# A change to a kernel

A Trainium2 kernel in raw Bass for eight cores. Each change is traced through the code before it is run; then its result is given, and at the end why.

## The inputs

From the reference program:

~~~python
kernel_name = 'mk_prb_d1_jaxref_1024_de68ec'
def setup_inputs(seed: int = 0):
    np.random.seed(seed)
    _w = jnp.asarray
    def _L0_attn_setup():
        import jax, jax.numpy as jnp
        import numpy as np
        DIM = 1024
        EPS = 1e-12
        def _rmsnorm(x, gamma):
            norm = jnp.sqrt(jnp.sum(x * x, axis=-1, keepdims=True))
            scale = jnp.asarray(np.sqrt(x.shape[-1]), x.dtype)
            return x / jnp.maximum(norm, EPS) * scale * gamma
        key = jax.random.key(seed)
        k1, k2, k3 = jax.random.split(key, 3)
        b, n, d = (2, 4096, DIM)
        x = jax.random.normal(k1, (b, n, d), dtype=jnp.float32)
        w_qkva = jax.random.normal(k2, (3 * d, d), dtype=jnp.float32) * (1.0 / np.sqrt(d))
        gamma = jnp.ones((d,), dtype=jnp.float32)
        return {'x': x, 'gamma': gamma, 'w_qkva': w_qkva}
    _L0_attn_in = _L0_attn_setup()
    def _L0_ffn_setup():
        import jax, jax.numpy as jnp
        import numpy as np
        LN_EPS = 1e-05
        def layernorm(x, g, b):
            mu = jnp.mean(x, axis=-1, keepdims=True)
            var = jnp.mean((x - mu) ** 2, axis=-1, keepdims=True)
            return (x - mu) * jax.lax.rsqrt(var + LN_EPS) * g + b
        def act_quant_fake(x):
            scale = 127.0 / jnp.clip(jnp.max(jnp.abs(x), axis=-1, keepdims=True), 1e-05)
            return jnp.clip(jnp.round(x * scale), -128.0, 127.0) / scale
        def weight_quant_fake(w):
            scale = 1.0 / jnp.clip(jnp.mean(jnp.abs(w)), 1e-05)
            return jnp.clip(jnp.round(w * scale), -1.0, 1.0) / scale
        def bitlinear(x, w, b):
            dqx = act_quant_fake(x)
            dqw = weight_quant_fake(w)
            return jnp.einsum('btd,hd->bth', dqx, dqw) + b
        key = jax.random.key(seed)
        ks = jax.random.split(key, 5)
        B, T, D, H = (8, 4096, 1024, 4096)
        return {'x': jax.random.normal(ks[0], (B, T, D), dtype=jnp.float32), 'ln1_g': jnp.ones((D,), jnp.float32), 'ln1_b': jnp.zeros((D,), jnp.float32), 'w1': jax.random.normal(ks[1], (H, D), dtype=jnp.float32) * (1.0 / np.sqrt(D)), 'b1': jax.random.normal(ks[2], (H,), dtype=jnp.float32) * 0.02, 'ln2_g': jnp.ones((H,), jnp.float32), 'ln2_b': jnp.zeros((H,), jnp.float32), 'w2': jax.random.normal(ks[3], (D, H), dtype=jnp.float32) * (1.0 / np.sqrt(H)), 'b2': jax.random.normal(ks[4], (D,), jnp.float32) * 0.02}
    _L0_ffn_in = _L0_ffn_setup()
    _d = {
        "L0_attn_x": _L0_attn_in["x"],
        "L0_attn_gamma": _L0_attn_in["gamma"],
        "L0_attn_w_qkva": _L0_attn_in["w_qkva"],
        "L0_ffn_ln1_g": _L0_ffn_in["ln1_g"],
        "L0_ffn_ln1_b": _L0_ffn_in["ln1_b"],
        "L0_ffn_w1": _L0_ffn_in["w1"],
        "L0_ffn_b1": _L0_ffn_in["b1"],
        "L0_ffn_ln2_g": _L0_ffn_in["ln2_g"],
        "L0_ffn_ln2_b": _L0_ffn_in["ln2_b"],
        "L0_ffn_w2": _L0_ffn_in["w2"],
        "L0_ffn_b2": _L0_ffn_in["b2"],
    }
    _x0 = _d["L0_attn_x"]
    _d["L0_attn_x"] = jax.random.normal(jax.random.fold_in(jax.random.key(seed), 1), (8, 4096, 1024), dtype=_x0.dtype)
    del _x0
    return _d
~~~

## The kernel

This version passes the check below. Parts that the changes do not touch are left out, as marked.

~~~python
import ml_dtypes
import numpy as np
from contextlib import ExitStack
import concourse.bass as bass
import concourse.mybir as mybir
from concourse.mybir import AluOpType as A, ActivationFunctionType as ACT
from concourse.bass_utils import run_bass_kernel_spmd
F32 = mybir.dt.float32
BF16 = mybir.dt.bfloat16
FP16 = mybir.dt.float16
FP8 = mybir.dt.float8e4
I32 = mybir.dt.int32
# ... lines 13 to 15 left out
D = 1024
H = 4096
NG = 8
NTL = 32
NSLOT = 64
# ... lines 21 to 50 left out
        return 7 + j * 13 // 32
    if j < 96:
        return 22 + (j - 32) * 24 // 64
    return 48 + (j - 96) * 15 // 32
# ... lines 55 to 64 stand in the diff
    return n if n < 4 else (n - 4) % 3
WQ_DVE = (0, 1, 3, 4, 6, 7, 9, 10, 12, 15, 16, 18, 21, 22)
WQ_ACT = (2, 5, 8, 11, 13, 14, 17, 19, 20, 23)
def build_program():
    nc = bass.Bass("TRN2", target_bir_lowering=False)
    x_h = nc.dram_tensor("x", [SEQ, D], F32, kind="ExternalInput").ap()
    wq_h = nc.dram_tensor("wq", [NWQ, 128, D], F32, kind="ExternalInput").ap()
    w1_h = nc.dram_tensor("w1", [32, 128, D], F32, kind="ExternalInput").ap()
    w2_h = nc.dram_tensor("w2", [32, 128, D], F32, kind="ExternalInput").ap()
    gam_h = nc.dram_tensor("gamma", [128, 8], F32, kind="ExternalInput").ap()
    b2_h = nc.dram_tensor("b2", [128, 8], F32, kind="ExternalInput").ap()
    g1_h = nc.dram_tensor("ln1g", [128, D], F32, kind="ExternalInput").ap()
# ... lines 77 to 84 left out
    with ExitStack() as outer:
        SEM = lambda name: outer.enter_context(nc.semaphore(name))
        SB = lambda *aa: outer.enter_context(nc.sbuf_tensor(*aa))
# ... lines 88 to 98 left out
        s_mmq = SEM("s_mmq")
# ... lines 100 to 108 left out
        s_wsgn = SEM("s_wsgn")
# ... lines 110 to 119 left out
        s_gel = SEM("s_gel")
        s_sq = SEM("s_sq")
        s_h1f = SEM("s_h1f")
# ... lines 123 to 125 left out
        s_d2 = SEM("s_d2")
        s_r2 = SEM("s_r2")
        s_q2 = SEM("s_q2")
        s_qt = [SEM(f"s_qt{c}") for c in range(4)]
        s_m2 = SEM("s_m2")
        s_t1 = SEM("s_t1")
        s_t2 = SEM("s_t2")
        s_t3 = SEM("s_t3")
        s_t4 = SEM("s_t4")
        s_sum = SEM("s_sum")
        s_ab = SEM("s_ab")
        s_bc = SEM("s_bc")
        s_be = SEM("s_be")
        s_ea = SEM("s_ea")
        s_eb = SEM("s_eb")
        s_of11 = SEM("s_of11")
        s_of12 = SEM("s_of12")
        s_of21 = SEM("s_of21")
        s_of22 = SEM("s_of22")
        s_acc11 = SEM("s_acc11")
        s_acc12 = SEM("s_acc12")
        s_acc21 = SEM("s_acc21")
        s_acc22 = SEM("s_acc22")
# ... lines 149 to 151 left out
        s_xo = [SEM(f"s_xo{r}") for r in range(4)]
        s_g2l = SEM("s_g2l")
# ... lines 154 to 156 left out
        W2T = W2F[:, :, :].bitcast(FP8).rearrange("p a (b e) -> p (a b) e", e=D)
        XB = SB("xb", [128, 3, D], F32)
        EAB = SB("eab", [128, D], F32)
# ... lines 160 to 169 left out
        SW = SB("sw", [128, 4], F32)
# ... lines 171 to 177 left out
        TA = SB("ta", [128, 16], F32)
# ... lines 179 to 183 left out
        ST_D2 = SB("st_d2", [128, 4], F32)
# ... lines 185 to 189 left out
        def ln1_scales(v, n):
            x_ready(v, n)
            if n >= 1:
                v.wait_ge(s_r1, 2 * n)
            else:
                v.wait_ge(s_wsgn, 46)
            v.scalar_tensor_tensor(U1[:, :], XS[x_slot(n)], ST_MU[:, n:n + 1], G1[:, :],
                                   A.subtract, A.mult).then_inc(s_l1x, 1)
            v.drain()
            v.scalar_tensor_tensor(U1[:, :], U1[:, :], ST_E[:, n:n + 1], BL1[:, :], A.mult, A.add)
            v.drain()
            v.reduce_max(TL[:, 0:1], U1[:, :], axis=AX, apply_absolute_value=True)
            v.drain()
            v.tensor_scalar(ST_M1[:, n:n + 1], TL[:, 0:1], 1e-5, 1.0 / 127.0, A.max, A.mult)
            v.drain()
            v.reciprocal(ST_S1[:, n:n + 1], ST_M1[:, n:n + 1])
            v.drain().then_inc(s_vd, 1)
# ... lines 207 to 211 left out
        def act_r1(sc, n):
            r = n % 2
            sc.wait_ge(s_vd, n + 1)
            if n >= 2:
                sc.wait_ge(s_xf[r], 16 * (n // 2))
            else:
                sc.wait_ge(s_tr, 31 + n)
            sc.activation(Q1H[:, r, :], U1[:, :], ACT.Identity, bias=CST[:, 2:3],
                          scale=ST_S1[:, n:n + 1]).then_inc(s_r1, 1)
            sc.activation(QX1[:, r, 1024:1152:32], ST_S1[:, n:n + 1].to_broadcast([128, 4]), ACT.Copy,
                          scale=SW[:, 0:1]).then_inc(s_r1, 1)
            sc.activation(ST_D1[:, n:n + 1], ST_M1[:, n:n + 1], ACT.Copy, scale=SW[:, 1:2]).then_inc(s_d1, 1)
# ... lines 224 to 229 left out
        with ExitStack() as stA:
            S = lambda *aa: stA.enter_context(nc.sbuf_tensor(*aa))
            WST = S("wst", [128, 4, D], F32)
            WQT = S("wqt", [128, NWQ, 8, 128], BF16)
# ... lines 234 to 240 left out
            GAM = S("gam", [128, 8], F32)
# ... lines 242 to 254 left out
            PS = [stA.enter_context(nc.psum_tensor(f"pa{b}", [128, 512], F32)) for b in range(6)]
# ... lines 256 to 259 left out
            def a_gpsimd(g):
                def wait_wq(K):
                    if K in WQ_DVE:
                        g.wait_ge(s_wqd, WQ_DVE.index(K) + 1)
                    else:
                        g.wait_ge(s_wqa, WQ_ACT.index(K) + 1)
# ... lines 266 to 279 left out
                def load_a(a):
                    if a < 8:
                        g.wait_ge(s_wsgn, a + 1)
# ... lines 283 to 287 left out
                for i in range(16):
                    load_a(8 + i)
                    g.wait_ge(s_wsgn, 8 + i + 1)
# ... lines 291 to 293 left out
                for m in range(24):
                    if m < 12:
                        g.wait_ge(s_wsgn, 32 + m + 1)
                    else:
                        g.wait_ge(s_wsgn, 32 + m + 4 + 1)
                    load_w(w2_h, m, m if m < 8 else m % 4)
                    if m == 17:
                        g.wait_ge(s_mmq, NSLOT - 8)
                        g.dma_start(G2[:, :], g2_h[:, :]).then_inc(s_g2l, 16)
# ... lines 303 to 307 left out
            def a_sync(sync):
                def load_x(m):
                    sync.dma_start(XS[m % 4], rows(x_h, m % NTL)).then_inc(s_xh[m % 4], 16)
# ... lines 311 to 334 left out
            def a_vector(v):
# ... lines 336 to 384 left out
                def norm(m):
# ... lines 386 to 389 left out
                    v.tensor_scalar(QX1[:, m % 2, 0:1024], XS[m % 4], CA[:, c:c + 1], CB[:, c:c + 1],
                                    A.mult, A.add).then_inc(s_xr, 1)
                def wq_item(K):
                    b = K % 16
                    v.wait_ge(s_wl[b], 16 * (K // 16 + 1))
                    v.tensor_tensor(
                        WQT[:, K, :, :], buf[b].rearrange("p (c e) -> p c e", c=8),
                        GAM[:, :].unsqueeze(2).to_broadcast([128, 8, 128]), A.mult).then_inc(s_wqd, 1)
                def round_item(j):
                    kind, w, c, b, loads, o = job(j)
                    v.wait_ge(s_wl[b], 16 * loads)
                    v.tensor_scalar(buf[b], buf[b], SW[:, 2 * w:2 * w + 1], MAGIC, A.mult, A.add).then_inc(s_wrnd, 1)
# ... lines 402 to 404 left out
                def mean_scale(w):
                    v.wait_ge(s_mean, w + 1)
                    v.tensor_scalar(SW[:, 2 * w + 1:2 * w + 2], PM[:, w:w + 1], 1.0 / (4096.0 * 1024.0), 1e-5,
                                    A.mult, A.max).then_inc(s_msc, 1)
# ... lines 409 to 420 left out
                for s in range(NSLOT):
# ... lines 422 to 433 left out
                    v.tensor_tensor_scan(KS[:, s % 2, :], AF[:, s % 2, :], PS[3 * (s % 2) + 1][:, :],
                                         STATE[:, j:j + 1], A.mult, A.add).then_inc(s_scan, 1)
                    v.drain()
                    v.wait_ge(s_mmq, s + 1)
                    v.tensor_tensor(AF[:, s % 2, :], PS[3 * (s % 2) + 2][:, :], KS[:, s % 2, :],
                                    A.mult).then_inc(s_mul, 1)
# ... lines 440 to 479 left out
            def a_scalar(sc):
# ... lines 481 to 496 left out
                def wq_act(K):
                    b = K % 16
                    sc.wait_ge(s_wl[b], 16 * (K // 16 + 1))
                    for c in range(8):
                        a = sc.activation(WQT[:, K, c, :], buf[b][:, 128 * c:128 * (c + 1)], ACT.Copy,
                                          scale=GAM[:, c:c + 1])
# ... lines 503 to 509 left out
                def sign_item(j):
# ... lines 511 to 516 left out
                    sc.activation(dst, buf[b], ACT.Sign, bias=CST[:, 1:2], saturate=False).then_inc(s_wsgn, 1)
# ... lines 518 to 554 left out
            def a_tensor(t):
# ... lines 556 to 567 left out
                for s in range(NSLOT):
# ... lines 569 to 587 left out
                    for q in range(3):
                        if i == 0:
                            if 3 * j + q in WQ_DVE:
                                t.wait_ge(s_wqd, WQ_DVE.index(3 * j + q) + 1)
                            else:
                                t.wait_ge(s_wqa, WQ_ACT.index(3 * j + q) + 1)
# ... lines 594 to 598 left out
                        for c in range(8):
                            mm = t.matmul(PS[3 * (s % 2) + q][:, :], WQT[:, 3 * j + q, c, :],
                                          XRF[:, i % 2, c, :], start=(c == 0), stop=(c == 7))
                        mm.then_inc((s_mma, s_mmk, s_mmq)[q], 1)
                        for m in turn.get(q, ()):
                            xr_t(m)
        with ExitStack() as stB:
# ... lines 606 to 613 stand in the diff
            U2 = S("u2", [128, H], F32)
            SQJ = S("sqj", [128, D], BF16)
            ATL = S("atl", [128, D], BF16)
            OF = S("of", [128, 512], F32)
            PP = [stB.enter_context(nc.psum_tensor(f"pp{b}", [128, 1024], F32)) for b in range(4)]
            EA = EAB[:, 0:512]
            EB = EAB[:, 512:1024]
            B11 = W2T[:, 0:KW, 0:512]
            B12 = W2T[:, 0:KW, 512:1024]
            B21 = W2T[:, KW:2 * KW, 0:512]
            B22 = W2T[:, KW:2 * KW, 512:1024]
            T1 = W2X[:, 0, :, :]
            T2 = W2X[:, 1, :, :]
            T3 = B12
            T4 = W2X[:, 2, :, :]
            A11 = QX2F[:, 0, 0:KW, :]
            A12 = QX2F[:, 0, KW:2 * KW, :]
            A21 = QX2F[:, 1, 0:KW, :]
            A22 = QX2F[:, 1, KW:2 * KW, :]
# ... lines 633 to 639 stand in the diff
            def b_gpsimd(g):
                def stored(n):
                    s = x_slot(n)
                    g.wait_ge(s_xo[s], 16 if n < 4 else 16 * ((n - 4) // 3 + 2))
                def add_store(n):
# ... lines 645 to 650 left out
                    g.tensor_tensor(XS[s], XS[s], ATL[:, :], A.add).then_inc(s_add, 1)
                    g.wait_ge(s_add, n + 1)
                    g.dma_start(rows(out_h, n), XS[s]).then_inc(s_xo[s], 16)
                def next_x(n):
                    s = x_slot(n)
                    stored(n - 3 if n >= 7 else n - 4)
                    g.dma_start(XS[s], rows(x_h, n)).then_inc(s_xl[s], 16)
                def rsd(n):
                    r = n % 2
                    g.wait_ge(s_var, n + 1)
                    g.tensor_tensor(RSD[:, r:r + 1], VAR[:, r:r + 1], EXPO[:, :], A.pow).then_inc(s_pow, 1)
                def accumulate(n, half, ready, src, done):
                    P = n // 2
# ... lines 664 to 717 stand in the diff
                        accumulate(2 * P, 1, s_of12, EA, s_acc12)
                        if b + 5 < NTL:
                            next_x(b + 5)
                    else:
                        accumulate(2 * P, 0, s_of11, OF[:, :], s_acc11)
                        accumulate(2 * P, 1, s_of12, EA, s_acc12)
                    accumulate(2 * P + 1, 0, s_of21, OF[:, :], s_acc21)
                    accumulate(2 * P + 1, 1, s_of22, EB, s_acc22)
                g.wait_ge(s_acc11, 16 * NP)
                g.wait_ge(s_acc12, 16 * NP)
                g.wait_ge(s_acc21, 16 * NP)
                g.wait_ge(s_acc22, 16 * NP)
            def b_sync(sync):
# ... lines 731 to 734 left out
                def sp_qx2(n):
                    P, t = divmod(n, 2)
                    for c in range(4):
                        sync.wait_ge(s_q2, 4 * n + c + 1)
# ... lines 739 to 744 stand in the diff
                            QX2F[:, t, 8 * c:8 * (c + 1), :],
                            QX2O[:, 1024 * c:1024 * (c + 1)]).then_inc(s_qt[c], 16)
                for r in range(2):
                    sync.wait_ge(s_ats[r], 16 * NG)
# ... lines 749 to 753 left out
                sync.wait_ge(s_wsgn, 64)
# ... lines 755 to 765 left out
            def b_vector(v):
                def head(n):
                    r = n % 2
                    v.wait_ge(s_sq, 4 * (n + 1))
                    v.tensor_reduce(TA[:, 0:2], GT[:, r, :, :], axis=AX, op=A.add)
                    v.drain()
                    v.tensor_scalar(TA[:, 2:4], TA[:, 0:2], 1.0 / 4096.0, None, A.mult)
                    v.drain()
                    v.scalar_tensor_tensor(TA[:, 4:5], TA[:, 2:3], TA[:, 2:3], TA[:, 3:4], A.mult, A.subtract,
                                           reverse1=True)
# ... lines 776 to 782 stand in the diff
                            v.wait_ge(s_ats[h], 16 * NG)
                    for c in range(4):
# ... lines 785 to 792 stand in the diff
                    v.tensor_scalar(TA[:, 5:6], VAR[:, r:r + 1], 0.5, None, A.mult)
                    v.drain()
                    v.wait_ge(s_pow, n + 1)
                    v.scalar_tensor_tensor(TA[:, 6:7], RSD[:, r:r + 1], TA[:, 5:6], RSD[:, r:r + 1], A.mult, A.mult)
                    v.drain()
                    v.scalar_tensor_tensor(TA[:, 9:10], TA[:, 6:7], 1.5, RSD[:, r:r + 1], A.subtract, A.mult,
# ... lines 799 to 802 left out
                    v.scalar_tensor_tensor(U2[:, :], U2[:, :], TA[:, 9:10], BL2[:, :], A.mult, A.add).then_inc(s_p2, 1)
                    v.drain()
                def scales(n):
                    r = n % 2
                    v.reduce_max(TA[:, 11:12], U2[:, :], axis=AX, apply_absolute_value=True)
                    v.drain()
                    if n >= 2:
                        v.wait_ge(s_d2, n - 1)
                    v.tensor_scalar(ST_M2[:, r:r + 1], TA[:, 11:12], 1e-5, 1.0 / 127.0, A.max, A.mult)
                    v.drain()
                    v.reciprocal(ST_S2[:, r:r + 1], ST_M2[:, r:r + 1])
                    v.drain().then_inc(s_vsc, 1)
                def quant2(n):
                    for c in range(4):
# ... lines 817 to 854 stand in the diff
                head(0)
# ... lines 856 to 862 stand in the diff
                affine(1)
                scales(1)
                ln1_scales(v, 4)
                quant2(1)
# ... lines 867 to 907 stand in the diff
                    g = 4 * n + c
                    P, i = divmod(g, 8)
                    u = 2 * ((base(P) + i // 2) % 2) + i % 2
# ... lines 911 to 919 stand in the diff
                    o = 4 * n + c
# ... lines 921 to 927 stand in the diff
                    square(n, c)
                def round2(n, c):
                    r = n % 2
                    sc.wait_ge(s_vsc, n + 1)
                    if n >= 1:
                        sc.wait_ge(s_qt[c], 16 * n)
                    if c == 1:
                        if n >= 4:
                            sc.wait_ge(s_of12, n // 2 - 1)
                            sc.wait_ge(s_of22, n // 2 - 1)
                        sc.activation(ST_D2[:, n % 4:n % 4 + 1], ST_M2[:, r:r + 1], ACT.Copy,
                                      scale=SW[:, 3:4]).then_inc(s_d2, 1)
                    sc.activation(QX2O[:, 1024 * c:1024 * (c + 1)], U2[:, 1024 * c:1024 * (c + 1)], ACT.Identity,
                                  bias=CST[:, 2:3], scale=ST_S2[:, r:r + 1]).then_inc(s_r2, 1)
                def seed_b(P):
                    a, b, c, e = banks(P)
                    sc.wait_ge(s_m2, m2(P, 1))
                    sc.activation(b, a, ACT.Copy).then_inc(s_ab, 1)
                def keep_e(P):
                    a, b, c, e = banks(P)
# ... lines 948 to 958 stand in the diff
                    a, b, c, e = banks(P)
                    sc.wait_ge(s_m2, m2(P, 6))
                    sc.activation(c, b, ACT.Copy).then_inc(s_bc, 1)
                def seed_e(P):
                    a, b, c, e = banks(P)
                    sc.wait_ge(s_m2, m2(P, 7))
                    sc.activation(e, b, ACT.Copy).then_inc(s_be, 1)
                def out11(P):
                    a, b, c, e = banks(P)
                    n = 2 * P
                    sc.wait_ge(s_m2, m2(P, 2))
                    sc.wait_ge(s_d2, n + 1)
# ... lines 971 to 976 stand in the diff
                    sc.wait_ge(s_m2, m2(P, 4))
                    sc.wait_ge(s_acc11, 16 * (P + 1))
                    sc.activation(OF[:, :], b, ACT.Copy, scale=ST_D2[:, n % 4 + 1:n % 4 + 2]).then_inc(s_of21, 1)
                sc.wait_ge(s_mmq, NSLOT)
                sc.wait_ge(s_atb, NSLOT)
                first(0, 0)
                gelu(0, 1)
                act_r1(sc, 2)
                square(0, 1)
                first(0, 2)
                act_r1(sc, 3)
                first(0, 3)
                for c in range(4):
                    first(1, c)
                first(2, 0)
                for c in range(4):
                    round2(0, c)
                first(2, 1)
                first(2, 2)
                first(2, 3)
                first(3, 0)
                round2(1, 0)
                round2(1, 1)
# ... lines 1000 to 1052 stand in the diff
                    for r in range(2):
                        t.wait_ge(s_xf[r], 16 * (P + 1))
                        for q in range(4):
                            i = 4 * r + q
                            u = 2 * ((base(P) + i // 2) % 2) + i % 2
                            if i == 0:
                                if P == 0:
                                    t.wait_ge(s_wsgn, 32)
                                    t.wait_ge(s_g1l, 16 * 6)
                                    t.wait_ge(s_sig, NSLOT)
                                    t.wait_ge(s_scan, NSLOT - 1)
                                    t.wait_ge(s_mul, NSLOT - 1)
                                else:
                                    t.wait_ge(s_gel, 6 if P == 1 else 8 * P)
                            if i == 2:
                                if P == 0:
                                    t.wait_ge(s_scan, NSLOT)
                                    t.wait_ge(s_mul, NSLOT)
                                    t.wait_ge(s_xe, NTL)
                                elif P == 1:
                                    t.wait_ge(s_gel, 8)
                                else:
                                    t.wait_ge(s_of11, P - 1)
                                    t.wait_ge(s_of12, P - 1)
                                    t.wait_ge(s_of21, P - 1)
                                    t.wait_ge(s_of22, P - 1)
                            if i == 4 or i == 6:
                                t.wait_ge(s_gel, 8 * P + i - 2)
                            if q % 2 == 0:
                                o = [PP[u + h // 2][:, 512 * (h % 2):512 * (h % 2 + 1)] for h in range(4)]
                                for h in range(4):
                                    w = 512 * (q // 2)
                                    t.matmul(o[h], XF1[32 * h:32 * h + 1, r, 8, :], B1R[32 * h:32 * h + 1, w:w + 512],
                                             start=True, stop=False)
                            for h in range(2):
                                for k in range(8):
                                    mm = t.matmul(o[2 * (q % 2) + h], XF1H[:, r, k, :],
                                                  W1T[:, k, 1024 * q + 512 * h:1024 * q + 512 * (h + 1)],
                                                  start=False, stop=(k == 7))
                            mm.then_inc(s_m1, 1)
                def product(out, x, w, fresh, last):
                    for k in range(KW):
                        mm = t.matmul(out, x[:, k, :], w[:, k, :], start=(fresh and k == 0),
                                      stop=(last and k == KW - 1), skip_group_check=not fresh)
                    return mm
                def direct(out, r, half):
                    for k in range(2 * KW, 32):
                        mm = t.matmul(out, QX2F[:, r, k, :], W2T[:, k, 512 * half:512 * (half + 1)],
                                      start=False, stop=(k == 31), skip_group_check=True)
# ... lines 1102 to 1153 stand in the diff
                first(1)
                for P in range(NP):
                    second(P)
                    if P + 2 < NP:
                        first(P + 2)
# ... lines 1159 to 1206 left out
~~~

## The check

Each version is built for the chip and then run in the instruction-level simulator with its race detector on. The run must end, and the outputs must be finite and agree with the reference within bounds. A version can fail by a data race, a semaphore race, a deadlock, NaN or inf, wrong values, a read of memory that it has not written, or a refusal by the build. The simulator fills memory that was never written with NaN and refuses most reads of bytes that still belong to an earlier tile. The race detector takes semaphore waits and drains, with what follows from them, as order. Queue order serves between TensorE's matmuls and transposes, except in the row-tile case below; on another engine it does not order a compute instruction's write after an earlier compute instruction's read, whatever the distance. It also counts as data races, when nothing orders them, two engines on one PSUM bank and 32-partition quadrant, reads included; two matmuls from different row tiles of one tiling mode into one bank and quadrant; and two Pool instructions in which different Q7 cores both read or both write the same 16 partitions, the cores being counted from each operand's start partition. A wait on an engine's compute instruction covers its earlier compute instructions. Most reads of SBUF or PSUM bytes last written under another tensor's name are refused, padding included.

## Change 1, to the kernel above

~~~diff
--- before.py
+++ after.py
@@ -55,10 +55,14 @@
 SUM_SLOT = (20, 46)
 NP = NTL // 2
 KW = 12
+ND = 3
+LATE = 6
 STEPS = (1, 5, 6, 2, 7, 3, 4, 8)
 STEPS_END = (1, 2, 5, 6, 7, 3, 4, 8)
+def steps(P):
+    return (2, 3, 4, 8) if P < ND else STEPS_END if P == NP - 1 else STEPS
 def m2(P, step):
-    return 8 * P + (STEPS_END if P in (0, NP - 1) else STEPS).index(step) + 1
+    return sum(len(steps(p)) for p in range(P)) + steps(P).index(step) + 1
 def base(P):
     return 0 if P < 2 else (P - 1) % 2
 def x_slot(n):
@@ -606,8 +610,8 @@
             S = lambda *aa: stB.enter_context(nc.sbuf_tensor(*aa))
             QX2F = S("qx2f", [128, 2, 32, 128], FP16)
             W2X = S("w2x", [128, 3, KW, 512], FP8)
-            H1 = S("h1", [128, 2, H], BF16)
-            SUM = S("sum", [128, 2, KW, 128], FP16)
+            H1 = S("h1", [128, 7, D], BF16)
+            SUM = S("sum", [128, 3, KW, 128], FP16)
             QX2O = S("qx2o", [128, H], FP16)
             G2 = S("g2", [128, H], BF16)
             BL2 = S("bl2", [128, H], BF16)
@@ -633,7 +637,7 @@
             S1 = SUM[:, 0, :, :]
             S2 = SUM[:, 1, :, :]
             S3 = A21
-            S4 = A11
+            S4 = SUM[:, 2, :, :]
             def banks(P):
                 u = 2 * base(P + 1)
                 return PP[u][:, 0:512], PP[u][:, 512:1024], PP[u + 1][:, 0:512], PP[u + 1][:, 512:1024]
@@ -664,54 +668,26 @@
                     g.wait_ge(ready, P + 1)
                     stored(n)
                     g.dma_start(rows(out_h, n)[:, 512 * half:512 * (half + 1)], src, accum_op=A.add).then_inc(done, 16)
-                def t1(k):
-                    g.wait_ge(s_wsgn, 32 + k + 2)
-                    g.tensor_tensor(T1[:, k:k + 2, :], B12[:, k:k + 2, :], B11[:, k:k + 2, :],
-                                    A.subtract, saturate=False).then_inc(s_t1, 1)
-                def t2(k):
-                    g.wait_ge(s_wsgn, 32 + KW + k + 2)
-                    g.wait_ge(s_t1, k // 2 + 1)
-                    g.tensor_tensor(T2[:, k:k + 2, :], B22[:, k:k + 2, :], T1[:, k:k + 2, :],
-                                    A.subtract, saturate=False).then_inc(s_t2, 1)
-                def t4(k):
-                    g.wait_ge(s_t2, k // 2 + 1)
-                    g.tensor_tensor(T4[:, k:k + 2, :], B21[:, k:k + 2, :], T2[:, k:k + 2, :],
-                                    A.subtract, saturate=False).then_inc(s_t4, 1)
-                g.wait_ge(s_mmq, NSLOT - 5)
-                for k in range(0, KW // 2, 2):
-                    t1(k)
                 g.wait_ge(s_mmq, NSLOT)
                 g.dma_start(BL2[:, :], bl2_h[:, :]).then_inc(s_bl2, 16)
-                for k in range(KW // 2, KW, 2):
-                    t1(k)
                 add_store(0)
                 rsd(0)
                 add_store(1)
                 next_x(4)
-                for k in range(0, KW, 2):
-                    t2(k)
-                    if k == 2:
-                        next_x(5)
+                next_x(5)
                 rsd(1)
                 add_store(2)
-                for k in range(0, KW, 2):
-                    t4(k)
-                    if k == 2:
-                        next_x(6)
+                next_x(6)
                 add_store(3)
                 for P in range(NP):
                     a, b = 2 * P + 2, 2 * P + 3
-                    early = P in (0, NP - 1)
                     if P < NP - 1:
-                        if early:
-                            accumulate(2 * P, 0, s_of11, OF[:, :], s_acc11)
                         rsd(a)
                         if a + 2 < NTL:
                             add_store(a + 2)
                         if a + 5 < NTL:
                             next_x(a + 5)
-                        if not early:
-                            accumulate(2 * P, 0, s_of11, OF[:, :], s_acc11)
+                        accumulate(2 * P, 0, s_of11, OF[:, :], s_acc11)
                         rsd(b)
                         if b + 2 < NTL:
                             add_store(b + 2)
@@ -739,6 +715,8 @@
                         if P >= 1:
                             if t == 0:
                                 sync.wait_ge(s_m2, m2(P - 1, 3))
+                            elif P <= ND:
+                                sync.wait_ge(s_m2, m2(P - 1, 8))
                             else:
                                 sync.wait_ge(s_m2, m2(P - 1, 7 if 8 * c + 8 <= KW else 4 if 8 * c + 8 <= 2 * KW else 8))
                         sync.dma_start_transpose(
@@ -776,7 +754,6 @@
                     v.drain()
                     v.tensor_scalar(VAR[:, r:r + 1], TA[:, 4:5], 0.0, 1e-5, A.max, A.add).then_inc(s_var, 1)
                 def center(n):
-                    r = n % 2
                     if n == 0:
                         v.wait_ge(s_g2l, 16)
                         for h in range(2):
@@ -785,8 +762,8 @@
                         e = slice(1024 * c, 1024 * (c + 1))
                         if n >= 1:
                             v.wait_ge(s_r2, 4 * (n - 1) + c + 1)
-                        p = v.scalar_tensor_tensor(U2[:, e], H1[:, r, e], TA[:, 2:3], G2[:, e], A.subtract, A.mult)
-                    p.then_inc(s_h1f, 1)
+                        v.scalar_tensor_tensor(U2[:, e], H1[:, (4 * n + c) % 7, :], TA[:, 2:3], G2[:, e],
+                                               A.subtract, A.mult).then_inc(s_h1f, 1)
                 def affine(n):
                     r = n % 2
                     v.drain()
@@ -817,38 +794,36 @@
                         v.wait_ge(s_r2, 4 * n + c + 1)
                         v.tensor_scalar(QX2O[:, 1024 * c:1024 * (c + 1)], QX2O[:, 1024 * c:1024 * (c + 1)],
                                         -HALF, None, A.add).then_inc(s_q2, 1)
-                def t3(k):
-                    v.wait_ge(s_wsgn, 32 + KW + k + KW // 2)
-                    v.wait_ge(s_t1, (k + KW // 2) // 2)
-                    v.tensor_tensor(T3[:, k:k + KW // 2, :], B22[:, k:k + KW // 2, :], B12[:, k:k + KW // 2, :],
-                                    A.subtract, saturate=False).then_inc(s_t3, 1)
+                def weight_sums(out, x, y, done):
+                    for k in range(0, KW, 3):
+                        v.tensor_tensor(out[:, k:k + 3, :], x[:, k:k + 3, :], y[:, k:k + 3, :],
+                                        A.subtract, saturate=False).then_inc(done, 1)
                 def sums(P):
                     for c in range((2 * KW + 7) // 8):
                         v.wait_ge(s_qt[c], 16 * (2 * P + 2))
-                    if P >= 1:
-                        v.wait_ge(s_m2, m2(P - 1, 6))
+                    if P > ND:
+                        v.wait_ge(s_m2, m2(P - 1, 3))
                     v.tensor_tensor(S1, A21, A22, A.add).then_inc(s_sum, 1)
                     v.drain()
                     v.tensor_tensor(S2, S1, A11, A.subtract).then_inc(s_sum, 1)
                     v.tensor_tensor(S3, A11, A21, A.subtract).then_inc(s_sum, 1)
                     v.drain()
-                def sum4(P):
-                    v.wait_ge(s_m2, m2(P, 1))
                     v.tensor_tensor(S4, A12, S2, A.subtract).then_inc(s_sum, 1)
                 def out12(P):
                     v.wait_ge(s_m2, m2(P, 3))
-                    v.wait_ge(s_ea, P + 1)
                     v.wait_ge(s_d2, 2 * P + 1)
                     n = (2 * P) % 4
-                    v.scalar_tensor_tensor(EA, banks(P)[2], ST_D2[:, n:n + 1], EA, A.mult, A.add).then_inc(s_of12, 1)
+                    c = banks(P)[2]
+                    v.wait_ge(s_ea, P - ND + 1)
+                    v.scalar_tensor_tensor(EA, c, ST_D2[:, n:n + 1], EA, A.mult, A.add).then_inc(s_of12, 1)
                 def out22(P):
                     v.wait_ge(s_m2, m2(P, 8))
-                    v.wait_ge(s_eb, P + 1)
                     v.wait_ge(s_d2, 2 * P + 2)
                     n = (2 * P + 1) % 4
-                    v.scalar_tensor_tensor(EB, banks(P)[3], ST_D2[:, n:n + 1], EB, A.mult, A.add).then_inc(s_of22, 1)
+                    e = banks(P)[3]
+                    v.wait_ge(s_eb, P - ND + 1)
+                    v.scalar_tensor_tensor(EB, e, ST_D2[:, n:n + 1], EB, A.mult, A.add).then_inc(s_of22, 1)
                 ln1_scales(v, 2)
-                t3(0)
                 ln1_scales(v, 3)
                 ln1_quant(v, 2)
                 ln1_quant(v, 3)
@@ -856,7 +831,6 @@
                 center(0)
                 affine(0)
                 scales(0)
-                t3(KW // 2)
                 head(1)
                 center(1)
                 quant2(0)
@@ -867,41 +841,45 @@
                 ln1_scales(v, 5)
                 ln1_quant(v, 4)
                 for P in range(NP):
-                    sums(P)
+                    a, b = 2 * P + 2, 2 * P + 3
+                    if ND <= P < LATE or P == NP - 1:
+                        sums(P)
                     if P == NP - 1:
-                        sum4(P)
                         out12(P)
                         out22(P)
                         break
-                    a, b = 2 * P + 2, 2 * P + 3
+                    head(a)
+                    center(a)
+                    if P >= LATE:
+                        sums(P)
                     if b + 2 < NTL:
                         ln1_quant(v, b + 2)
-                    if P == 0:
-                        sum4(P)
-                    head(a)
-                    center(a)
                     affine(a)
                     scales(a)
                     if P == 0:
-                        out12(P)
-                        out22(P)
-                    if a + 4 < NTL:
-                        ln1_scales(v, a + 4)
+                        weight_sums(T1, B12, B11, s_t1)
+                    if P == 1:
+                        weight_sums(T2, B22, T1, s_t2)
+                    if P == 2:
+                        weight_sums(T4, B21, T2, s_t4)
                     head(b)
                     center(b)
                     quant2(a)
-                    if P >= 1:
-                        sum4(P)
                     affine(b)
-                    if P >= 1:
+                    if P >= ND:
                         out12(P)
                     scales(b)
-                    if P >= 1:
+                    if P >= ND:
                         out22(P)
+                    if P == ND - 1:
+                        v.wait_ge(s_m2, m2(P, 8))
+                        weight_sums(T3, B22, B12, s_t3)
+                    if a + 4 < NTL:
+                        ln1_scales(v, a + 4)
+                    quant2(b)
                     if b + 4 < NTL:
                         ln1_scales(v, b + 4)
                         ln1_quant(v, a + 4)
-                    quant2(b)
             def b_scalar(sc):
                 def gelu(n, c):
                     r = n % 2
@@ -911,9 +889,9 @@
                     sc.wait_ge(s_m1, g + 1)
                     if c == 0:
                         sc.wait_ge(s_d1, n + 1)
-                    if n >= 2:
-                        sc.wait_ge(s_h1f, n - 1)
-                    sc.activation(H1[:, r, 1024 * c:1024 * (c + 1)], PP[u][:, :], ACT.Gelu,
+                    if g >= 7:
+                        sc.wait_ge(s_h1f, g - 6)
+                    sc.activation(H1[:, g % 7, :], PP[u][:, :], ACT.Gelu,
                                   scale=ST_D1[:, n:n + 1], accum_out=GT[:, r, 0, c:c + 1]).then_inc(s_gel, 1)
                 def square(n, c):
                     r = n % 2
@@ -921,7 +899,7 @@
                     sc.wait_ge(s_gel, o + 1)
                     if o >= 1:
                         sc.wait_ge(s_sq, o)
-                    sc.activation(SQJ[:, :], H1[:, r, 1024 * c:1024 * (c + 1)], ACT.Square,
+                    sc.activation(SQJ[:, :], H1[:, o % 7, :], ACT.Square,
                                   accum_out=GT[:, r, 1, c:c + 1]).then_inc(s_sq, 1)
                 def first(n, c):
                     gelu(n, c)
@@ -948,11 +926,8 @@
                     n = 2 * P
                     sc.wait_ge(s_m2, m2(P, 5))
                     sc.wait_ge(s_d2, n + 2)
-                    if P >= 1:
-                        sc.wait_ge(s_acc12, 16 * P)
-                        sc.wait_ge(s_acc22, 16 * P)
-                    else:
-                        sc.wait_ge(s_xo[3], 16)
+                    sc.wait_ge(s_acc12, 16 * P)
+                    sc.wait_ge(s_acc22, 16 * P)
                     sc.activation(EA, e, ACT.Copy, scale=ST_D2[:, n % 4:n % 4 + 1]).then_inc(s_ea, 1)
                     sc.activation(EB, e, ACT.Copy, scale=ST_D2[:, n % 4 + 1:n % 4 + 2]).then_inc(s_eb, 1)
                 def seed_c(P):
@@ -971,6 +946,23 @@
                     if P >= 1:
                         sc.wait_ge(s_acc21, 16 * P)
                     sc.activation(OF[:, :], a, ACT.Copy, scale=ST_D2[:, n % 4:n % 4 + 1]).then_inc(s_of11, 1)
+                def direct12(P):
+                    a, b, c, e = banks(P)
+                    n = 2 * P
+                    sc.wait_ge(s_m2, m2(P, 3))
+                    if P == 0:
+                        sc.wait_ge(s_xo[3], 16)
+                    else:
+                        sc.wait_ge(s_acc12, 16 * P)
+                    sc.activation(EA, c, ACT.Copy, scale=ST_D2[:, n % 4:n % 4 + 1]).then_inc(s_of12, 1)
+                def direct22(P):
+                    a, b, c, e = banks(P)
+                    n = 2 * P
+                    sc.wait_ge(s_m2, m2(P, 8))
+                    sc.wait_ge(s_d2, n + 2)
+                    if P >= 1:
+                        sc.wait_ge(s_acc22, 16 * P)
+                    sc.activation(EB, e, ACT.Copy, scale=ST_D2[:, n % 4 + 1:n % 4 + 2]).then_inc(s_of22, 1)
                 def out21(P):
                     a, b, c, e = banks(P)
                     n = 2 * P
@@ -1000,53 +992,50 @@
                 first(3, 1)
                 round2(1, 2)
                 round2(1, 3)
+                act_r1(sc, 4)
                 first(3, 2)
-                act_r1(sc, 4)
+                act_r1(sc, 5)
                 first(3, 3)
-                act_r1(sc, 5)
                 for P in range(NP):
                     n = 2 * P
-                    seed_b(P)
-                    if P in (0, NP - 1):
+                    if P == NP - 1:
+                        seed_b(P)
                         out11(P)
                         keep_e(P)
                         seed_c(P)
                         seed_e(P)
                         out21(P)
-                        if P == NP - 1:
-                            break
+                        break
+                    if P < ND:
                         for c in range(4):
                             round2(n + 2, c)
-                        act_r1(sc, n + 6)
-                        first(n + 4, 0)
-                        first(n + 4, 1)
+                        out11(P)
+                        direct12(P)
+                        out21(P)
+                        direct22(P)
+                    else:
+                        seed_b(P)
+                        keep_e(P)
+                        seed_c(P)
                         for c in range(4):
-                            round2(n + 3, c)
-                        first(n + 4, 2)
-                        first(n + 4, 3)
-                        first(n + 5, 0)
-                        act_r1(sc, n + 7)
-                        for c in range(1, 4):
-                            first(n + 5, c)
-                        continue
-                    keep_e(P)
-                    seed_c(P)
+                            round2(n + 2, c)
+                        out11(P)
+                        seed_e(P)
+                        out21(P)
+                    ahead = 4 if P < ND else 2 if P < LATE else 0
+                    if n + 4 < NTL:
+                        for c in range(ahead):
+                            first(n + 4, c)
                     for c in range(4):
-                        round2(n + 2, c)
-                    out11(P)
-                    seed_e(P)
+                        round2(n + 3, c)
                     if n + 6 < NTL:
                         act_r1(sc, n + 6)
-                    out21(P)
-                    for c in range(4):
-                        round2(n + 3, c)
                     if n + 4 < NTL:
-                        for c in range(4):
+                        for c in range(ahead, 4):
                             first(n + 4, c)
-                        first(n + 5, 0)
                         if n + 7 < NTL:
                             act_r1(sc, n + 7)
-                        for c in range(1, 4):
+                        for c in range(4):
                             first(n + 5, c)
             def b_tensor(t):
                 def first(P):
@@ -1102,52 +1091,62 @@
                     return mm
                 def second(P):
                     a, b, c, e = banks(P)
-                    for step in (STEPS_END if P in (0, NP - 1) else STEPS):
+                    t.wait_ge(s_gel, min(8 * P + 14, 4 * NTL))
+                    if P == 0:
+                        t.wait_ge(s_wsgn, 64)
+                    if P < ND:
+                        for step, out, r, half in ((2, a, 0, 0), (3, c, 0, 1), (4, b, 1, 0), (8, e, 1, 1)):
+                            for h in range(4):
+                                t.wait_ge(s_qt[h], 16 * (2 * P + r + 1))
+                                for k in range(8 * h, 8 * (h + 1)):
+                                    mm = t.matmul(out, QX2F[:, r, k, :], W2T[:, k, 512 * half:512 * (half + 1)],
+                                                  start=(k == 0), stop=(k == 31))
+                            mm.then_inc(s_m2, 1)
+                        return
+                    p = P - ND
+                    for step in steps(P):
                         if step == 1:
-                            if P == 0:
-                                t.wait_ge(s_wsgn, 64)
-                            t.wait_ge(s_gel, min(8 * P + 14, 4 * NTL))
                             for h in range((KW + 7) // 8):
                                 t.wait_ge(s_qt[h], 16 * (2 * P + 1))
                             mm = product(a, A11, B11, True, True)
                         if step == 5:
-                            t.wait_ge(s_sum, 4 * P + 1)
-                            if P == 0:
-                                t.wait_ge(s_t1, KW // 2)
+                            t.wait_ge(s_sum, 4 * p + 1)
+                            if p == 0:
+                                t.wait_ge(s_t1, KW // 3)
                             mm = product(e, S1, T1, True, True)
                         if step == 6:
-                            t.wait_ge(s_sum, 4 * P + 2)
-                            t.wait_ge(s_ab, P + 1)
-                            if P == 0:
-                                t.wait_ge(s_t2, KW // 2)
+                            t.wait_ge(s_sum, 4 * p + 2)
+                            t.wait_ge(s_ab, p + 1)
+                            if p == 0:
+                                t.wait_ge(s_t2, KW // 3)
                             mm = product(b, S2, T2, False, True)
                         if step == 2:
-                            t.wait_ge(s_ab, P + 1)
+                            t.wait_ge(s_ab, p + 1)
                             for h in range(4):
                                 t.wait_ge(s_qt[h], 16 * (2 * P + 1))
                             product(a, A12, B21, False, False)
                             mm = direct(a, 0, 0)
                         if step == 7:
-                            t.wait_ge(s_sum, 4 * P + 3)
-                            t.wait_ge(s_bc, P + 1)
-                            if P == 0:
-                                t.wait_ge(s_t3, 2)
+                            t.wait_ge(s_sum, 4 * p + 3)
+                            t.wait_ge(s_bc, p + 1)
+                            if p == 0:
+                                t.wait_ge(s_t3, KW // 3)
                             mm = product(b, S3, T3, False, True)
                         if step == 3:
-                            t.wait_ge(s_sum, 4 * P + 4)
-                            t.wait_ge(s_bc, P + 1)
+                            t.wait_ge(s_sum, 4 * p + 4)
+                            t.wait_ge(s_bc, p + 1)
                             product(c, S4, B22, False, False)
                             mm = direct(c, 0, 1)
                         if step == 4:
-                            t.wait_ge(s_be, P + 1)
+                            t.wait_ge(s_be, p + 1)
                             t.wait_ge(s_qt[3], 16 * (2 * P + 2))
-                            if P == 0:
-                                t.wait_ge(s_t4, KW // 2)
+                            if p == 0:
+                                t.wait_ge(s_t4, KW // 3)
                             product(b, A22, T4, False, False)
                             mm = direct(b, 1, 0)
                         if step == 8:
-                            t.wait_ge(s_ea, P + 1)
-                            t.wait_ge(s_eb, P + 1)
+                            t.wait_ge(s_ea, p + 1)
+                            t.wait_ge(s_eb, p + 1)
                             mm = direct(e, 1, 1)
                         mm.then_inc(s_m2, 1)
                 first(0)
~~~

### Trace

1. The hunks in order.
 - Constants: `ND = 3`, `LATE = 6`, `steps(P)`, and `m2` as a running sum.
 - Allocation: `H1` becomes `[128, 7, D]` BF16 and `SUM` becomes `[128, 3, KW, 128]` FP16. `S4` moves from `A11` to `SUM[:, 2]`.
 - Pool: `t1`, `t2`, `t4` and the `NSLOT - 5` wait go. The x loads and `accumulate` are reordered.
 - Sync: a new guard on the QX2F slot 1 transpose for `P <= ND`.
 - Vector: per-quarter `s_h1f`, `weight_sums`, `sums` after ND, and a new loop order.
 - Scalar: H1 ring of 7, `direct12`, `direct22`, and a new loop order.
 - TensorE: a plain second matmul for P < 3, with `p = P - ND` counts afterwards.

2. `m2` values. P = 0..2 have 4 steps each: `m2(0,2)=1`, `m2(0,8)=4`, `m2(2,8)=12`. P = 3 gives `m2(3,1)=13`, and P = 15 starts at 12+12*8+1 = 109. `second` loops in the same orders with one increment per step, so the counts agree.

3. H1 ring. Tile-quarter g uses slot g % 7. Gelu g = 7 waits `s_h1f >= 1`, which is the read of g = 0 by `center`. `square(g)` follows on the scalar queue, and `head(n)` waits `s_sq >= 4(n+1)` before `center(n)`, so that `s_h1f` also follows the square reads. Can the ring stall the prologue? Before `round2(0,0)` the scalar queue runs through `first(2,0)`, g = 8, needing `s_h1f >= 2`. `center(0)` supplies 4 without any `round2`. `first(3,0)`, g = 12, needs 6; `center(1)` quarters 0 and 1 need `s_r2` of 1 and 2, from `round2(0)`, which is earlier. `first(3,3)`, g = 15, needs 9, which is `center(2)` quarter 0. That needs `s_r2 >= 5` from `round2(1,0)`, also earlier, and vector's preceding `ln1_scales(v, 5)` and `ln1_quant(v, 4)` have `act_r1(4)` ahead of `first(3,3)`. So the ring does not stall the prologue.

4. Weight sums. T1 is formed at P = 0, T2 at 1, T4 and T3 at 2. Does vector see the signs of W2T, now that the `s_wsgn` waits are gone? Those signs are scalar activations issued before the b-phase squares, and `head` waits `s_sq`, which covers earlier scalar instructions. T3 overwrites B12: `v.wait_ge(s_m2, m2(P, 8))` with P = 2 waits 12, after TensorE's last plain use of B12. Drains in `head` and `affine` separate T1, T2 and T4 as producer and reader. Each T issues 4 increments, matching `KW // 3`.

5. PSUM for P < 3. `second(P)` waits gelu 8P+14, after which the two bank pairs of `banks(P)` have been read. Each of the four groups opens its own bank with `start=(k == 0)`. `first(P+2)` waits all four `s_of` counters at P+1 before reusing them, and the direct outputs increment those. The early accumulators wait `s_xo[3]` or the earlier `s_acc`.

6. QX2F slot 1 at P = 1..3 waits `m2(P-1, 8)`, covering steps 4 and 8 of the previous pair. S4 no longer overwrites A11, and its inputs come after the `s_qt` waits. For P > 3, `m2(P-1, 3)` is behind steps 5 and 6 in STEPS, so S1, S2 and S4 are free.

7. Sizes per partition. H1 goes from 16384 to 14336 bytes, SUM from 6144 to 9216. The net is +1024, and every tensor declared after SUM moves up by 1024. The total cannot be formed. But phase B tensors reuse phase A bytes, so what does the shift meet?

8. Phase A: WST takes 4*4096 = 16384, at relative 0..16384. WQT with 24 items takes 24*2048 = 49152, at 16384..65536. Old phase B: QX2F 0..16384, W2X to 34816, H1 to 51200, SUM to 57344, QX2O to 65536, G2 65536..73728, BL2 73728..81920.

9. What lies at 65536 in phase A? XRF is read as `XRF[:, i % 2, c, :]` with 8 chunks of 512 columns; at BF16 a slot is 8192 bytes. The declaration is in left-out lines, so its place is inferred. The inference has support. WQT waits happen only at `i == 0` and `STATE[:, j:j + 1]` is carried over i, so i = s // 8 and j = s % 8. G2 is loaded after `g.wait_ge(s_mmq, NSLOT - 8)`, 56 slots, exactly when i = 6, slot 0, is finished. BL2 waits `NSLOT`, when i = 7, slot 1, is finished. Old G2 and BL2 are each 8192 bytes, fitting XRF slots 0 and 1 at 65536 and 73728. The removed `NSLOT - 5` wait fits too: T1's first 3072 bytes lay over WQT items 0 and 1, last used at s = 56.

10. New phase B: H1 34816..49152, SUM to 58368, QX2O to 66560, G2 66560..74752. G2's last 1024 bytes now cover 73728..74752, which is XRF slot 1, chunk c = 0. The G2 DMA still waits only for 56, while slots 56..63 read `XRF[:, 1, 0, :]` up to `s_mmq` 64. Does the `s_wsgn` wait before `load_w` close it? For m = 17 it asks 32+17+4+1 = 54, a weight sign, not a matmul. Nothing printed orders the DMA after those reads.

11. Other shifted tensors: U2's first write in `center(0)` waits `s_ats`. QX2O crosses into slot 0, but scalar has waited `s_mmq` 64 by then. ATL's loads stand partly in left-out lines.

12. The schedule rework holds in the traced places. The forecast rests on the unchanged early G2 load, whose tail now lands on bytes that the last eight slots' matmuls still read. That unordered write and read would be reported as a data race before any wrong value shows. The remaining doubt is the unprinted XRF declaration.

Verdict before the run: it fails with a data race (chance of passing: 14 in 100).

### Result

The version failed with a data race.

~~~text
RaceCondition: Single-core race (core 0)
WRITE(g2) without proper synchronization with prior op READ(xrf) which is PE instruction #1691, but this WRITE is only synchronized with PE instructions through #1658. The current op is SDMA packets on SWDGE queue 0 (qPoolDynamic) engines 0,1,2,3,4,5,6,7,8,9,10,11,12,13,14,15 (#128 on engine 0).
Prior Instruction I-9233 :  PE Matmult out=[dt.float32@pa5_set:[[512, 128], [1, 512]]] in=[dt.bfloat16@xrf_set+4096:[[8192, 128], [1, 512]], dt.bfloat16@wqt_set+11264:[[24576, 128], [1, 128]]] start_tensor_calc=True stop_tensor_calc=False tile_size=(128, 128) tile_position=(0, 0) 
Current Instruction I-282 :  PL DMACopy out=[dt.bfloat16@g2_set:[[4096, 128], [1, 4096]]] in=[dt.float32@ln2g_set:[[4096, 128], [1, 4096]]] queue=qPoolDynamic mode=Copy oob_is_err=True cce_op=AluOpType.bypass single_packet=False ant_dge_precooked=False  update:S[s_g2l]+=16
~~~

## Trying a fix

Steps 9 and 10 found it: `QX2O` ends at 66560, so `G2` reaches 74752 over `XRF` slot 1, chunk 0, the `xrf_set+4096` operand. The load waits only `NSLOT - 8`. Waiting `NSLOT` could starve the interleaved sign work, so the fix returns `G2` to 65536; later tensors move onto likely dead bytes.

~~~diff
--- before.py
+++ after.py
@@ -612,12 +612,12 @@
             W2X = S("w2x", [128, 3, KW, 512], FP8)
             H1 = S("h1", [128, 7, D], BF16)
-            SUM = S("sum", [128, 3, KW, 128], FP16)
             QX2O = S("qx2o", [128, H], FP16)
+            BL2 = S("bl2", [128, H], BF16)
             G2 = S("g2", [128, H], BF16)
-            BL2 = S("bl2", [128, H], BF16)
-            U2 = S("u2", [128, H], F32)
             SQJ = S("sqj", [128, D], BF16)
             ATL = S("atl", [128, D], BF16)
             OF = S("of", [128, 512], F32)
+            U2 = S("u2", [128, H], F32)
+            SUM = S("sum", [128, 3, KW, 128], FP16)
             PP = [stB.enter_context(nc.psum_tensor(f"pp{b}", [128, 1024], F32)) for b in range(4)]
             EA = EAB[:, 0:512]
~~~

16384 + 18432 + 14336 + 8192 + 8192 = 65536, so `G2` again covers only slot 0. `BL2` moves onto `WQT` bytes and waits `NSLOT`. `SQJ`, `ATL` and `OF` land in slot 1, whose reads end at slot 63; `U2` keeps its `s_ats` waits, and `SUM` is first written at P = 3. The total is unchanged. The remaining risk is a second fault in the reworked schedule, or a left-out guard that relied on an old place. Chance of passing: 80 in 100.

The patched version passed the check.

The pass confirms that the patched layout, with `G2` off the bytes of `XRF` slot 1, is enough; it was not run on a chip. The patch cures the fault by placement: it adds no wait, keeps the early load, the H1 ring and the whole schedule, and gives up nothing of the change. The new places of `SQJ`, `ATL`, `OF`, `U2` and `SUM` were tested only together; the first 2048 bytes of `U2`, at 79872, also lie in slot 1 by this layout. The `NSLOT - 8` wait is also not the only order that the load has: Pool's waits on `s_wsgn` come before it, and the message shows order beyond slot 55. They still do not reach the read of `#1691`. That sign work would starve under a `NSLOT` wait rests on left-out lines and was not run.

## Why change 1 failed

Against compute reads, an early load into a reused SBUF stack is ordered only by its engine's waits and drains, with what follows from them. Before the change, the tensors ahead of `G2` added up to 65536 bytes, so it covered `XRF` slot 0 alone, and 56 slots were enough.

The Trainium skill's page "Trainium Architecture — The Big Picture" states that engines synchronize only through semaphores, so a DMA that Pool issues comes after a TensorE read only if Pool's waits reach that read. On a chip the load could overwrite moving-operand data still in use, giving wrong values; not run.

The trace in hindsight. The forecast was right, by the real cause. Step 10 decided it, on the places that steps 8 and 9 had worked out. Its claim that nothing orders the load after the reads of slots 56 to 63 is too broad. The read in the message is of item 11 (`wqt_set+11264`) into `pa5`, which is `j` = 3, `q` = 2 of slot 59. Slots 56 to 58 alone hold 72 matmuls, so `#1658`, only 33 instructions before `#1691`, lies past slot 55. The sign is no matmul, but a wait on it also carries what Scalar had waited for; that this is the source of the extra order is inferred, since those Scalar lines are left out.

Step 9 inferred XRF's place from its uses, since its declaration is left out; the message settles its row length and the overlap. It also shows `wqt_set` with a row of 24576 elements, as step 8 computed. Step 11 left ATL open; the patched version moves ATL and passes, which does not settle its place in the failing version.

The failure came too early to test steps 2 to 6 on the schedule. The patched version keeps that schedule line for line and passes, which supports them.

To carry over. When a tensor in a reused SBUF stack changes size, recompute the byte range of every tensor declared after it, and see that Pool's waits, with what follows from them, reach the last reader of the bytes that each early load now covers, or place its tensor off those bytes.
